# A change to a kernel

A Trainium2 kernel in raw Bass. Each change is traced through the code before it is run; then its result is given, and at the end why.

## The inputs

From the reference program:

~~~python
kernel_name = 'mk_recurrent_d2_jaxref_r4_5c9c62'
~~~

The reference program's inputs, by name, type and shape:

~~~text
L0_attn_x: float32 [8, 512, 256]
L0_attn_W_in: float32 [256, 64]
L0_attn_b_in: float32 [64]
L0_attn_W_gate: float32 [256, 256]
L0_attn_b_gate: float32 [256]
L0_attn_A: float32 [64, 64]
L0_attn_Bm: float32 [64, 64]
L0_attn_C: float32 [256, 64]
L0_attn_D: float32 [256, 64]
L0_attn_W_out: float32 [256, 256]
L0_attn_b_out: float32 [256]
L0_ffn_wf: float32 [256, 256]
L0_ffn_uf: float32 [256, 256]
L0_ffn_bf: float32 [256]
L0_ffn_wi: float32 [256, 256]
L0_ffn_ui: float32 [256, 256]
L0_ffn_bi: float32 [256]
L0_ffn_wc: float32 [256, 256]
L0_ffn_uc: float32 [256, 256]
L0_ffn_bc: float32 [256]
L0_ffn_wo: float32 [256, 256]
L0_ffn_uo: float32 [256, 256]
L0_ffn_bo: float32 [256]
L0_ffn_in_c: float32 [256]
L1_attn_W_key: float32 [256, 256]
L1_attn_W_query: float32 [256, 256]
L1_attn_W_value: float32 [256, 256]
L1_attn_W_proj: float32 [256, 256]
L1_ffn_prototypes: float32 [32, 256]
L1_ffn_B: float32 [32, 16, 256]
L1_ffn_A: float32 [32, 256, 16]
L1_ffn_bias: float32 [32, 256]
L1_ffn_temp: float32 []
~~~

## The kernel

This version passes the check below. Parts that the changes do not touch are left out, as marked.

~~~python
from contextlib import ExitStack
import concourse.bass as bass
from concourse import mybir
F32 = mybir.dt.float32
BF16 = mybir.dt.bfloat16
U32 = mybir.dt.uint32
ALU = mybir.AluOpType
ACT = mybir.ActivationFunctionType
AX = mybir.AxisListType
B, T, D = 8, 512, 256
ST = 64
P = 128
KT = D // P
NT = T // P
H, HD = 16, 16
# ... lines 16 to 21 stand in the diff
PAIRS = [(0, 0), (0, 1), (0, 2), (1, 0), (1, 1), (2, 0)]
BLOCKS = [(0, 3), (3, 2), (5, 1)]
KS = len(PAIRS) * HD
KM = KS + 2
# ... lines 26 to 29 left out
G = 4
GH = H // G
ROWS = [(3, 0, 1), (3, 1, 1), (3, 2, 1), (3, 3, 1), (2, 0, 1), (2, 1, 1), (2, 2, 1), (2, 3, 1), (1, 0, 2), (1, 2, 2),
        (0, 0, 4)]
SU = len(ROWS)
STEP_OF = (0, 0, 0, 1, 1, 2, 2, 3, 3, 4, 4)
TQ = 5 * GH // 2
TU = G * TQ
# ... lines 38 to 44 left out
        self.sem, self.per, self.step, self.credit = handle, per, step, credit
    def at(self, it, n):
        return it * (self.per * self.step) + (n * self.step + self.credit)
def two_layers(nc, a, out):
    ctx = ExitStack()
    with ctx:
        def sb(name, shape, dt=F32):
            return ctx.enter_context(nc.sbuf_tensor(name, shape, dt))
        def sem(name):
            return ctx.enter_context(nc.semaphore(name))
        def count(name, per, credit=1):
            return Count(sem(name), per, credit=credit)
# ... lines 57 to 63 stand in the diff
        qk_d = nc.dram_tensor("qk_d", (SPLIT, 2, HD, H, T), BF16, kind="Internal").ap()
        HU = sb("HU", [P, B, T])
# ... lines 66 to 74 left out
        ident = sb("ident", [P, P])
# ... lines 76 to 79 left out
        mhalf = sb("mhalf", [P, NT])
        eps = sb("eps", [P, NT])
# ... lines 82 to 90 left out
        K6 = sb("K6", [P, H, T], BF16)
        XT = sb("XT", [P, KT, T])
        GT = sb("GT", [P, KT, T])
        WX = sb("WX", [P, NT, D])
        X1 = sb("X1", [P, NT, D])
        XNB = sb("XNB", [P, NT, D])
        YS = sb("YS", [P, KT, T])
        SG = sb("SG", [P, NT, D])
        S1 = sb("S1", [P, NT, D])
        XT1 = sb("XT1", [P, KT, T])
        QF = sb("QF", [P, 2 * KT, T])
# ... lines 102 to 111 stand in the diff
        rst = sb("rst", [P, NT])
        mrs = sb("mrs", [P, NT])
# ... lines 114 to 124 left out
        wmt = sb("wmt", [P, NT, P])
# ... lines 126 to 128 left out
        AT = sb("AT", [P, NT, D])
# ... lines 130 to 145 left out
        w_in = part(KT, ST)
        w_ab = part(WIDE)
        w_gate = part(KT, D)
        w_x = part(3, KT, D)
        w_c = part(3, KT, D)
        w_wo = part(KT, D)
        w_uo = part(KT, D)
        b_in = part(1)
        b_z = part(4, KT)
        HB = part(2 * STEPS, B)
        XB = part(2, KT, HALF)
        CT = part(KT, T)
        c0 = part(KT)
        TG = part(3, KT, HALF)
# ... lines 160 to 166 stand in the diff
        HMT = part(NR // P, T)
        HM = part(T)
        VA = part(NT, H, 32)
        R1 = YS[:, :, :].rearrange("p a b -> p (a b)").rearrange("p (t o) -> p t o", t=NT)
        bo = OS[:, 0:D]
        HMS = (HM, QF[:, 3, :])
        AO = QF[:, 0:KT, :]
        PS = ctx.enter_context(nc.psum_tensor("PS", [P, 8, 512], F32))
# ... lines 175 to 177 left out
        const = sem("const")
        init = sem("init")
# ... lines 180 to 196 stand in the diff
        c_h = count("c_h", 2 * STEPS)
        c_z = count("c_z", 2 * 5)
        c_t = count("c_t", 2 * 8, 7)
        c_w = count("c_w", 2)
        c_c = count("c_c", 2 * 4, 5)
        c_hs = [count(f"c_hs{n}", n + 1) for n in range(2)]
        c_gs = dcount("c_gs", 2)
        c_ws = dcount("c_ws", 2)
# ... lines 205 to 211 left out
        l_xt, l_gt, l_wx, l_x, l_st = (dcount(n, 1) for n in ("l_xt", "l_gt", "l_wx", "l_x", "l_st"))
        x_n = count("x_n", NT)
        y_mm = count("y_mm", KT)
        y_v = count("y_v", KT)
        y_p = count("y_p", 2)
        g_h = count("g_h", 1)
        p_xn = count("p_xn", 1)
        p_hq = count("p_hq", 1)
        g_t = count("g_t", 3)
        p_sg = count("p_sg", 1)
        s_mm = count("s_mm", 2)
        s_v = count("s_v", 2)
        s_p = count("s_p", 2)
        n_st = count("n_st", 2 * NT)
        n_rs = count("n_rs", 2)
        n_mr = count("n_mr", 2)
        n_xn = count("n_xn", NT)
        n_x2 = count("n_x2", NT)
        n_tr = count("n_tr", KT)
        n_xt = count("n_xt", KT)
        q_mm = count("q_mm", 4)
        q_e = count("q_e", 4)
        q_r = count("q_r", 4)
        q_1 = count("q_1", 2)
        q_2 = count("q_2", 2)
        q_st = dcount("q_st", SPLIT)
        x_sv = dcount("x_sv", 1)
        x_ld = dcount("x_ld", 1)
        q_ld = [dcount(f"q_ld{n}", 2 * len(BLOCKS)) for n in range(G)]
        v_mm = count("v_mm", 2)
        v_e = count("v_e", 2)
        d_mm = count("d_mm", 1)
        d_v = count("d_v", 14)
        d_p = count("d_p", 1)
        d_e = count("d_e", 1)
        d_m = count("d_m", 2 * NT)
        m_mm = count("m_mm", G * SU)
        m_r = count("m_r", G * SU)
        m_t = count("m_t", G)
        m_a = count("m_a", G)
        m_h = count("m_h", G)
        m_ld = [dcount(f"m_ld{n}", 2) for n in range(G)]
        h_mm = count("h_mm", NT)
        h_v = count("h_v", NT)
        h_t = count("h_t", NT, 2)
        h_e = count("h_e", NT)
        w_t = count("w_t", 1)
        w_e = count("w_e", NT)
        e_mm = count("e_mm", 2)
        e_t = count("e_t", 2)
        e_v = count("e_v", 2)
        t_mm = count("t_mm", TU)
        t_e = count("t_e", TU, 2)
        o_mm = count("o_mm", G, 2)
        o_e = count("o_e", 4)
# ... lines 267 to 270 left out
        r_e = count("r_e", KT)
# ... lines 272 to 274 left out
        x_v = a["L0_attn_x"].rearrange("b (j p) d -> b p j d", p=P)
# ... lines 276 to 290 left out
        loads_b = [
            (w_uo, rows(a["uoT"])), (w_cd[0:ST, :], a["CT"]), (w_cd[ST:P, :], a["DT"]),
# ... lines 293 to 296 left out
            *((w_bias[j * NP:(j + 1) * NP, :], a["bias"]) for j in range(NT)),
            (bout[:, :], a["b_out"].partition_broadcast(P)), (bo[:, :], a["bo"].partition_broadcast(P)),
        ]
# ... lines 300 to 358 stand in the diff
                hold()
                sp.wait_ge(p_sg.sem, p_sg.at(b, 0))
                hold()
                sp.wait_ge(x_n.sem, x_n.at(b, 0))
# ... lines 363 to 369 stand in the diff
                sp.wait_ge(n_xn.sem, n_xn.at(b, 0))
                sp.dma_start(X1[:, :, :], x_v[bass.ds(b, 1)].rearrange("o p j d -> p (o j) d")).then_inc(l_x.sem, 16)
            def save_x1(b):
                sp.wait_ge(s_p.sem, s_p.at(b, 2))
                sp.dma_start(x1_d[bass.ds(b, 1)].rearrange("o p j d -> p (o j) d"), X1[:, :, :]
                             ).then_inc(x_sv.sem, 16)
# ... lines 376 to 395 left out
            def load_operands(b, g, after):
# ... lines 397 to 402 left out
                for at, n in BLOCKS:
                    first = PAIRS[at][0]
                    rows_of = slice(at * HD, (at + n) * HD)
# ... lines 406 to 425 left out
                    load_operands(b + 1, 0, True)
                    load_operands(b + 1, 1, True)
# ... lines 428 to 439 stand in the diff
            save_x1(0)
            load_rows(1)
# ... lines 442 to 445 left out
            stage0(0, True, first=True)
            with sp.Fori(0, B - 2) as b:
# ... lines 448 to 457 left out
            load_x1(B - 1, False)
            sp.wait_ge(z_o.sem, 16 * (B + 1))
# ... lines 460 to 466 stand in the diff
            g_.memset(negmask_t[:, :], 0.0).then_inc(const, 1)
            g_.memset(eps[:, :], EPS).then_inc(const, 1)
            g_.memset(halves[:, :], 0.5).then_inc(const, 1)
            g_.memset(mhalf[:, :], -0.5).then_inc(const, 1)
            g_.memset(minus[:, :], -1.0).then_inc(const, 1)
            g_.memset(half1[:, :], 0.5).then_inc(const, 1)
            g_.memset(ones[:, :], 1.0).then_inc(const, 1)
            g_.iota(iota[:, :], pattern=[[1, NP]], base=0, channel_multiplier=0,
                    allow_small_or_imprecise_dtypes=True).then_inc(const, 1)
            pool.wait_ge(const, 10)
            g_.affine_select(out=ident[:, :], in_=ident[:, :], compare_op=ALU.not_equal, fill=1.0, base=0,
                             pattern=[[-1, P]], channel_multiplier=1).then_inc(const, 1)
            g_.affine_select(out=negmask[:, :], in_=negmask[:, :], compare_op=ALU.is_ge, fill=-BIG, base=0,
                             pattern=[[-1, P]], channel_multiplier=1).then_inc(const, 1)
            g_.affine_select(out=negmask_t[:, :], in_=negmask_t[:, :], compare_op=ALU.is_ge, fill=-BIG, base=0,
# ... lines 482 to 498 stand in the diff
                at = b * (2 * STEPS) + n * STEPS
                pool.wait_ge(c_hs[n].sem, c_hs[n].at(b, 0))
                g_.tensor_copy(HB[ST:P, n * STEPS:(n + 1) * STEPS], place(HU, ST, P, at, STEPS)
                               ).then_inc(c_u[n].sem, 1)
            def keep_states(b, n, last=0):
                at = b * (2 * STEPS) + n * STEPS
                pool.wait_ge(c_u[1 - n].sem, c_u[1 - n].at(b, 1 if n == 0 else 2 - last))
                pool.wait_ge(c_h.sem, c_h.at(b, (n + 1) * STEPS))
                if n == 0:
                    g_.tensor_copy(place(HU, 0, ST, at, STEPS), HB[0:ST, 1:STEPS + 1]
                                   ).then_inc(c_hs[n].sem, 1)
                else:
                    g_.tensor_copy(place(HU, 0, ST, at, STEPS - 1), HB[0:ST, STEPS + 1:2 * STEPS]
                                   ).then_inc(c_hs[n].sem, 1)
# ... lines 513 to 526 stand in the diff
            pool.wait_ge(f_act, 1)
            pool.wait_ge(c_gs.sem, 16 * (2 * B + 1))
            pool.wait_ge(c_ws.sem, 16 * (2 * B + 1))
            g_.memset(VA[:, :, :, :], 0.0).then_inc(f_set, 1)
            pool.wait_ge(f_set, 1)
            g_.memset(VA[:, :, :, HD:HD + 1], 1.0).then_inc(f_set, 1)
            def add_final(b):
                pool.wait_ge(l_wx.sem, l_wx.at(b, 1))
# ... lines 535 to 597 left out
            with pool.Fori(0, B - 2) as b:
# ... lines 599 to 602 left out
            stage1(B - 2, True, False)
# ... lines 604 to 643 stand in the diff
                                     XB[:, n, k], k == 0, k == 1, c_z if m == k == 1 else None, 3, m))
                for j in range(2):
                    for k in range(KT):
                        work.append((PS[:, 4, j * D:(j + 1) * D], XB[:, n, k, j * P:(j + 1) * P], w_wo[:, k],
                                     k == 0, k == 1, c_z if j == k == 1 else None, 4, j))
                assert len(work) == STEPS
                pe.wait_ge(c_u[n].sem, c_u[n].at(b, 1))
                pe.wait_ge(c_x[n].sem, c_x[n].at(b, 1))
                for s, (o, lhs, rhs, first, last, done, z, m) in enumerate(work):
                    step = n * STEPS + s
                    pe.wait_ge(c_h.sem, c_h.at(b, step))
                    pe.matmul(PS[0:WIDE, 7, 0:B], w_ab, HB[:, step], start=True, stop=True
                              ).then_inc(c_mm.sem, 1)
                    if m == 0 and first:
                        if z < 3:
                            pe.wait_ge(c_t.sem, c_t.at(b, 8 * n - 8 + 2 * z + 2))
                        elif z == 3:
# ... lines 661 to 680 stand in the diff
            pe.wait_ge(ld_b, 16 * len(loads_b))
            pe.wait_ge(c_c.sem, 8 * B + c_c.credit)
            pe.wait_ge(c_t.sem, 16 * B + c_t.credit)
            for j in range(NT):
                for k in range(KT):
                    mm = pe.matmul(PS[:, j // 2, j % 2 * D:(j % 2 + 1) * D], CT[:, k, j * P:(j + 1) * P],
                                   w_uo[:, k], start=(k == 0), stop=(k == KT - 1))
            mm.then_inc(f_pe, 1)
# ... lines 689 to 698 left out
            def leave(b, n):
# ... lines 700 to 703 left out
                for j in (2 * n, 2 * n + 1):
                    for k in range(KT):
                        mm = pe.matmul(tokens(6, j), YS[:, k, j * P:(j + 1) * P], w_out[:, k],
                                       start=(k == 0), stop=(k == KT - 1))
                mm.then_inc(s_mm.sem, 1)
            def normal_turn(b):
                pe.wait_ge(v_e.sem, v_e.at(b - 1, 2))
                pe.wait_ge(n_xn.sem, n_xn.at(b, NT))
                for k in range(KT):
                    for j in range(NT):
                        mm = pe.transpose(PS[:, 6 + k, j * P:(j + 1) * P], S1[:, j, k * P:(k + 1) * P],
                                          ident[:, :])
                    mm.then_inc(n_tr.sem, 1)
            def query_key(b, n):
# ... lines 718 to 721 left out
                for k in range(KT):
                    mm = pe.matmul(PS[:, 6 + n % 2, :], w_qk[:, n // 2, k, n % 2 * P:(n % 2 + 1) * P],
# ... lines 724 to 969 left out
            project(B - 1, 1)
# ... lines 971 to 998 stand in the diff
                    nxt = (step + 1) % (2 * STEPS)
                    if s == 0:
                        act.wait_ge(c_hs[n].sem, c_hs[n].at(b, 0))
                    s_.activation(HB[0:ST, nxt], PS[0:ST, 7, 0:B], ACT.Tanh).then_inc(c_h.sem, 1)
                    if s in tasks:
                        z, m = tasks[s]
                        if m == 0:
                            act.wait_ge(c_z.sem, c_z.at(b, 5 * n + z + 1))
                            if z < 3:
                                act.wait_ge(c_c.sem, c_c.at(b, 4 * n))
                            else:
                                act.wait_ge(c_gs.sem, c_gs.at(b, n))
                        dst = TG[:, z, m] if z < 3 else GS[:, m]
# ... lines 1012 to 1020 stand in the diff
            def normal_again(b, half):
                if half == 0:
                    act.wait_ge(l_st.sem, l_st.at(b, 1))
# ... lines 1024 to 1031 stand in the diff
                    s_.activation(WX[:, :, :], WX[:, :, :], ACT.Tanh).then_inc(g_t.sem, 1)
                elif n == 1:
                    act.wait_ge(g_t.sem, g_t.at(b, 1))
                    act.wait_ge(s_p.sem, s_p.at(b, 0))
                    act.wait_ge(n_x2.sem, n_x2.at(b, 0))
                    s_.activation(SG[:, :, :], WX[:, :, :], ACT.Tanh, scale=0.5).then_inc(g_t.sem, 1)
                else:
                    act.wait_ge(g_t.sem, g_t.at(b, 2))
# ... lines 1040 to 1045 left out
            def normalise(b, upto):
                act.wait_ge(n_mr.sem, n_mr.at(b, 2))
                for j in range(upto):
                    s_.activation(S1[:, j], X1[:, j], ACT.Identity, scale=rst[:, j:j + 1],
                                  bias=mrs[:, j:j + 1]).then_inc(n_xn.sem, 1)
# ... lines 1051 to 1220 left out
            take_heads(B - 1, 0)
            store(B - 1)
# ... lines 1223 to 1229 stand in the diff
                v_.memset(scratch[:, :], 0.0)
            v_.memset(HB[0:ST, 0], 0.0)
            v_.memset(w_ab[:, ST:], 0.0).then_inc(init, 1)
            def aggregate(st, b, base, parts, to):
                dve.wait_ge(st.sem, st.at(b, base + NT))
# ... lines 1235 to 1257 stand in the diff
            dve.wait_ge(temps, 1)
            v_.tensor_scalar(ntemp[:, :], atemp[:, :], 0.1, None, ALU.max).then_inc(init, 1)
            dve.wait_ge(init, 4)
# ... lines 1261 to 1270 stand in the diff
                v_.scalar_tensor_tensor(out=CA, in0=TG[:, 1], scalar=1.0, in1=TG[:, 2], op0=ALU.add,
                                        op1=ALU.mult).then_inc(c_c.sem, 1)
                dve.wait_ge(c_c.sem, c_c.at(b, 4 * n + 2))
                v_.tensor_tensor(c, c, CA, ALU.add).then_inc(c_c.sem, 1)
                dve.wait_ge(c_c.sem, c_c.at(b, 4 * n + 3))
                v_.tensor_scalar(c, c, 0.5, None, ALU.mult).then_inc(c_c.sem, 1)
# ... lines 1277 to 1285 stand in the diff
                               QF[:, n, :].rearrange("p (k h d) -> p k d h", k=KT, h=H)).then_inc(w_p, 1)
            dve.wait_ge(f_pe, 1)
            v_.tensor_copy(p2[:, :], PS[:, 5, 0:NP]).then_inc(f_p2, 1)
            for n in range(2):
                v_.tensor_tensor(UC[:, 2 * n:2 * n + 2], PS[:, n, :].rearrange("p (j d) -> p j d", d=D),
                                 bo[:, :].unsqueeze(1).to_broadcast([P, 2, D]), ALU.add).then_inc(f_e, 1)
# ... lines 1292 to 1315 left out
            def last(b, c):
# ... lines 1317 to 1581 left out
~~~

## The check

Each version is built for the chip and then run in the instruction-level simulator with its race detector on. The run must end, and the outputs must be finite and agree with the reference within bounds. A version can fail by a data race, a semaphore race, a deadlock, NaN or inf, wrong values, a read of memory that it has not written, or a refusal by the build. The simulator fills memory that was never written with NaN and refuses most reads of bytes that still belong to an earlier tile.

## Change 1, to the kernel above

~~~diff
--- before.py
+++ after.py
@@ -16,6 +16,7 @@
 NP, RANK = 32, 16
 NR = NP * RANK
 HALF = T // 2
+HT = NT // 2
 STEPS = T // B // 2
 EPS = 1e-5
 SPLIT = 3
@@ -57,7 +58,7 @@
         def dcount(name, per):
             return Count(sem(name), per, step=16, credit=16)
         xt_d = nc.dram_tensor("xt_d", (B, P, KT, T), F32, kind="Internal").ap()
-        st_d = nc.dram_tensor("st_d", (B, P, 2, NT), F32, kind="Internal").ap()
+        st_d = nc.dram_tensor("st_d", (B, P, 2 * NT), F32, kind="Internal").ap()
         gt_d = nc.dram_tensor("gt_d", (B, P, KT, T), F32, kind="Internal").ap()
         wx_d = nc.dram_tensor("wx_d", (B, P, NT, D), F32, kind="Internal").ap()
         x1_d = nc.dram_tensor("x1_d", (B, P, NT, D), F32, kind="Internal").ap()
@@ -102,10 +103,11 @@
         QB = sb("QB", [P, SPLIT, 2 * KT, T], BF16)
         OS = sb("OS", [P, T])
         SG2 = sb("SG2", [P, NT, D])
-        sst = sb("sst", [P, 2, 2, NT])
-        stb = sb("stb", [P, 2, NT])
-        amv = sb("amv", [P, 2, NT, 2])
-        abn = sb("abn", [P, 2, NT, 6])
+        sst = sb("sst", [P, B, 2, NT])
+        est = sb("est", [P, 2, 2, HT])
+        stb = sb("stb", [P, 2 * NT])
+        amv = sb("amv", [P, B, HT, 2])
+        abn = sb("abn", [P, B, HT, 6])
         minus = sb("minus", [P, NT])
         bnst = sb("bnst", [P, NT, 6])
         mv = sb("mv", [P, NT, 2])
@@ -160,7 +162,10 @@
         GS = part(KT, HALF)
         WS = part(2, D)
         CA = part(KT, HALF)
-        xin, xnp, xtp = (X1, SG2), (SG, S1), (XT1, YS)
+        xin = [x[:, n * HT:(n + 1) * HT] for x in (X1, SG2, XNB, WX) for n in range(2)]
+        xnp = [x[:, n * HT:(n + 1) * HT] for x in (SG, S1) for n in range(2)]
+        xtp = [XB[:, n] for n in range(2)] + [x[:, :, n * HALF:(n + 1) * HALF] for x in (XT1, YS, XT) for n in range(2)]
+        xtl = xtp[2:4]
         ptsq = SG2[:, 0, 0:KT * NP].rearrange("p (a b) -> p a b", b=NP)
         used[0] = 0
         PR = part(2, 4, PW)
@@ -180,17 +185,28 @@
         temps = sem("temps")
         act_init = sem("act_init")
         carried = sem("carried")
-        a_x = [dcount(f"a_x{s}", 1) for s in range(2)]
-        a_st = count("a_st", 2 * (NT + NT))
-        a_rs = count("a_rs", 2 * 2)
-        a_mr = count("a_mr", 2 * 2)
-        a_xn = count("a_xn", 2)
-        a_tr = count("a_tr", 2 * KT)
-        a_xt = count("a_xt", 2 * KT)
-        a_u = count("a_u", 2)
-        a_ue = count("a_ue", 2)
-        a_sx = [dcount(f"a_sx{s}", 1) for s in range(2)]
-        a_ss = [dcount(f"a_ss{s}", 1) for s in range(2)]
+        a_x = [sem(f"a_x{i}") for i in range(B)]
+        a_st = sem("a_st")
+        a_rs = sem("a_rs")
+        a_mr = sem("a_mr")
+        a_xn = sem("a_xn")
+        a_tr = sem("a_tr")
+        a_xt = sem("a_xt")
+        a_u = sem("a_u")
+        a_ue = sem("a_ue")
+        a_sx = sem("a_sx")
+        b_x = [dcount(f"b_x{e}", 1) for e in range(2)]
+        b_st = count("b_st", 2 * 2 * HT)
+        b_rs = count("b_rs", 2 * 2)
+        b_mr = count("b_mr", 2 * 2)
+        b_sc = count("b_sc", 2)
+        b_xn = count("b_xn", 2)
+        b_tr = count("b_tr", 2, 2)
+        b_xt = count("b_xt", 2)
+        b_u = count("b_u", 2)
+        b_ue = count("b_ue", 2)
+        b_sx = [dcount(f"b_sx{e}", 1) for e in range(2)]
+        a_ss = sem("a_ss")
         c_x = [dcount(f"c_x{n}", 1) for n in range(2)]
         c_u = [count(f"c_u{n}", 1) for n in range(2)]
         c_mm = count("c_mm", 2 * STEPS)
@@ -300,59 +316,78 @@
         block = ctx.enter_context(nc.Block())
         @block.sync
         def _(sp):
-            for s in (*a_x, *a_sx, *a_ss, *c_x, c_gs, c_ws, l_xt, l_gt, l_wx, l_x, l_st, q_st, x_sv,
+            for s in (*b_x, *b_sx, *c_x, c_gs, c_ws, l_xt, l_gt, l_wx, l_x, l_st, q_st, x_sv,
                       x_ld, *q_ld, *m_ld, z_o):
                 sp.sem_inc(s.sem, s.credit)
-            def load_input(g, s):
-                sp.dma_start(xin[s][:, :, :], x_v[bass.ds(g * 2 + s, 1)].rearrange("o p j d -> p (o j) d")
-                             ).then_inc(a_x[s].sem, 16)
-            def prepass(g, more):
-                for s in range(2):
-                    sp.wait_ge(a_xn.sem, a_xn.at(g, s + 1))
-                    if more:
-                        load_input(g + 1, s)
-                for s in range(2):
-                    sp.wait_ge(a_xt.sem, a_xt.at(g, KT * (s + 1)))
-                    sp.dma_start(xt_d[bass.ds(g * 2 + s, 1)].rearrange("o p k t -> p (o k) t"), xtp[s][:, :, :]
-                                 ).then_inc(a_sx[s].sem, 16)
-                    sp.wait_ge(a_mr.sem, a_mr.at(g, 2 * (s + 1)))
-                    sp.dma_start(st_d[bass.ds(g * 2 + s, 1)].rearrange("o p c j -> p (o c) j"), sst[:, s]
-                                 ).then_inc(a_ss[s].sem, 16)
-            for s in range(2):
-                load_input(0, s)
+            for n in range(2):
+                sp.sem_inc(c_x[n].sem, 16)
+            def hold():
+                sp.sem_inc(carried, 1)
+            def load_late(it, e):
+                sp.dma_start(xin[e], x_v[bass.ds(2 * it + e, 1), :, HT:].rearrange("o p j d -> p (o j) d")
+                             ).then_inc(b_x[e].sem, 16)
+            def save_late(it, e):
+                sp.wait_ge(b_xt.sem, b_xt.at(it, e + 1))
+                hold()
+                sp.dma_start(xt_d[bass.ds(2 * it + e, 1), :, :, HALF:].rearrange("o p k t -> p (o k) t"), xtl[e]
+                             ).then_inc(b_sx[e].sem, 16)
+            def load_half(it, e, late):
+                sp.dma_start(XB[:, e], xt_d[bass.ds(2 * it + e, 1), :, :, late * HALF:(late + 1) * HALF]
+                             .rearrange("o p k t -> p (o k) t")).then_inc(c_x[e].sem, 16)
+            def save_half(it, e, late):
+                at = it + late * (B // 2)
+                sp.wait_ge(c_t.sem, c_t.at(at, 8 * (e + 1)))
+                hold()
+                sp.dma_start(gt_d[bass.ds(2 * it + e, 1), :, :, late * HALF:(late + 1) * HALF]
+                             .rearrange("o p k t -> p (o k) t"), GS).then_inc(c_gs.sem, 16)
+                sp.wait_ge(c_w.sem, c_w.at(at, e + 1))
+                hold()
+                sp.dma_start(wx_d[bass.ds(2 * it + e, 1), :, late * HT:(late + 1) * HT]
+                             .rearrange("o p j d -> p (o j) d"), WS).then_inc(c_ws.sem, 16)
             for dst, src in loads_in:
                 sp.dma_start(dst, src).then_inc(ld_in, 16)
+            for i in range(B):
+                sp.dma_start(xin[i], x_v[i, :, 0:HT]).then_inc(a_x[i], 16)
             for dst, src in loads:
                 sp.dma_start(dst, src).then_inc(ld_w, 16)
-            with sp.Fori(0, B // 2 - 1) as g:
-                prepass(g, True)
-            prepass(B // 2 - 1, False)
-            for s in (*a_sx, *a_ss):
-                sp.wait_ge(s.sem, 16 * (B // 2 + 1))
-            sp.wait_ge(a_ue.sem, B + 1)
-            def load_half(b, n):
-                sp.dma_start(XB[:, n], xt_d[bass.ds(b, 1), :, :, n * HALF:(n + 1) * HALF]
-                             .rearrange("o p k t -> p (o k) t")).then_inc(c_x[n].sem, 16)
-            def save_half(b, n):
-                sp.wait_ge(c_t.sem, c_t.at(b, 8 * (n + 1)))
-                sp.dma_start(gt_d[bass.ds(b, 1), :, :, n * HALF:(n + 1) * HALF]
-                             .rearrange("o p k t -> p (o k) t"), GS).then_inc(c_gs.sem, 16)
-                sp.wait_ge(c_w.sem, c_w.at(b, n + 1))
-                sp.dma_start(wx_d[bass.ds(b, 1), :, 2 * n:2 * n + 2]
-                             .rearrange("o p j d -> p (o j) d"), WS).then_inc(c_ws.sem, 16)
-            load_half(0, 0)
-            load_half(0, 1)
+            for i in range(B):
+                if i == 2:
+                    sp.wait_ge(a_xn, 2)
+                    for e in range(2):
+                        load_late(0, e)
+                sp.wait_ge(a_xt, i + 1)
+                sp.dma_start(xt_d[i, :, :, 0:HALF], xtp[i]).then_inc(a_sx, 16)
             for dst, src in loads_b:
                 sp.dma_start(dst, src).then_inc(ld_b, 16)
-            with sp.Fori(0, B - 1) as b:
-                save_half(b, 0)
-                sp.wait_ge(c_z.sem, c_z.at(b, 5))
-                load_half(b + 1, 0)
-                save_half(b, 1)
-                sp.wait_ge(c_z.sem, c_z.at(b, 10))
-                load_half(b + 1, 1)
-            def hold():
-                sp.sem_inc(carried, 1)
+            sp.wait_ge(a_sx, 16 * B)
+            def pair(it, late, more):
+                at = it + late * (B // 2)
+                for e in range(2):
+                    if not late:
+                        if more:
+                            sp.wait_ge(b_xn.sem, b_xn.at(it, e + 1))
+                            hold()
+                            load_late(it + 1, e)
+                        save_late(it, e)
+                    save_half(it, e, late)
+                    sp.wait_ge(c_z.sem, c_z.at(at, 5 * (e + 1)))
+                    hold()
+                    if more:
+                        load_half(it + 1, e, late)
+                    else:
+                        load_half(0, e, 1)
+            with sp.Fori(0, B // 2 - 1) as it:
+                pair(it, 0, True)
+            for e in range(2):
+                sp.wait_ge(b_sx[e].sem, b_sx[e].at(B // 2 - 1, 0))
+            pair(B // 2 - 1, 0, False)
+            for e in range(2):
+                sp.wait_ge(b_sx[e].sem, b_sx[e].at(B // 2, 0))
+            sp.wait_ge(b_sc.sem, b_sc.at(B // 2, 0))
+            sp.dma_start(st_d.rearrange("b p c -> p b c"), sst[:, :, :, :].rearrange("p b c j -> p b (c j)")
+                         ).then_inc(a_ss, 16)
+            with sp.Fori(0, B // 2 - 1) as it:
+                pair(it, 1, True)
             def load_gates(b):
                 one = bass.ds(b, 1)
                 sp.wait_ge(y_p.sem, y_p.at(b, 0))
@@ -363,7 +398,7 @@
                 sp.dma_start(XT[:, :, :], xt_d[one].rearrange("o p k t -> p (o k) t")).then_inc(l_xt.sem, 16)
                 sp.dma_start(GT[:, :, :], gt_d[one].rearrange("o p k t -> p (o k) t")).then_inc(l_gt.sem, 16)
                 sp.dma_start(WX[:, :, :], wx_d[one].rearrange("o p j d -> p (o j) d")).then_inc(l_wx.sem, 16)
-                sp.dma_start(stb[:, :, :], st_d[one].rearrange("o p c j -> p (o c) j")).then_inc(l_st.sem, 16)
+                sp.dma_start(stb[:, :], st_d[one].rearrange("o p c -> p (o c)")).then_inc(l_st.sem, 16)
             def load_rows(b):
                 sp.wait_ge(x_sv.sem, x_sv.at(b, 0))
                 hold()
@@ -428,12 +463,13 @@
             def stage3(b, more):
                 if more:
                     load_operands(b + 1, 2, True)
-            sp.wait_ge(c_gs.sem, c_gs.at(1, 0))
-            sp.wait_ge(c_ws.sem, c_ws.at(1, 0))
+            sp.wait_ge(c_gs.sem, c_gs.at(B // 2 + 1, 0))
+            sp.wait_ge(c_ws.sem, c_ws.at(B // 2 + 1, 0))
+            sp.wait_ge(a_ss, 16)
             load_gates(0)
             load_rows(0)
-            save_half(B - 1, 0)
-            save_half(B - 1, 1)
+            save_half(B // 2 - 1, 0, 1)
+            save_half(B // 2 - 1, 1, 1)
             sp.wait_ge(c_gs.sem, 16 * (2 * B + 1))
             sp.wait_ge(c_ws.sem, 16 * (2 * B + 1))
             load_gates(1)
@@ -460,7 +496,7 @@
         @block.gpsimd
         def _(pool):
             g_ = nc.gpsimd
-            for s in (a_rs, a_mr, n_mr, y_p, s_p, p_xn, p_hq, p_sg, n_rs, d_p, *c_u, *c_hs):
+            for s in (b_rs, b_mr, b_sc, n_mr, y_p, s_p, p_xn, p_hq, p_sg, n_rs, d_p, *c_u, *c_hs):
                 pool.sem_inc(s.sem, s.credit)
             g_.memset(ident[:, :], 0.0).then_inc(const, 1)
             g_.memset(negmask[:, :], 0.0).then_inc(const, 1)
@@ -482,17 +518,28 @@
                              pattern=[[1, P]], channel_multiplier=-1).then_inc(const, 1)
             pool.wait_ge(const, 13)
             g_.tensor_copy(identb[:, :], ident[:, :]).then_inc(const, 1)
-            with pool.Fori(0, B // 2) as g:
-                for s in range(2):
-                    pool.wait_ge(a_st.sem, a_st.at(g, 2 * NT * (s + 1)))
-                    pool.wait_ge(a_ss[s].sem, a_ss[s].at(g, 0))
-                    g_.tensor_tensor(sst[:, s, 0], amv[:, s, :, 1], eps[:, :], ALU.add).then_inc(a_rs.sem, 1)
-                    pool.wait_ge(a_rs.sem, a_rs.at(g, 2 * s + 1))
-                    g_.tensor_tensor(sst[:, s, 0], sst[:, s, 0], mhalf[:, :], ALU.pow).then_inc(a_rs.sem, 1)
-                    g_.tensor_tensor(sst[:, s, 1], amv[:, s, :, 0], minus[:, :], ALU.mult).then_inc(a_mr.sem, 1)
-                    pool.wait_ge(a_rs.sem, a_rs.at(g, 2 * s + 2))
-                    pool.wait_ge(a_mr.sem, a_mr.at(g, 2 * s + 1))
-                    g_.tensor_tensor(sst[:, s, 1], sst[:, s, 1], sst[:, s, 0], ALU.mult).then_inc(a_mr.sem, 1)
+            for i in range(B):
+                pool.wait_ge(a_st, 2 * HT * (i + 1))
+                g_.tensor_tensor(sst[:, i, 0, 0:HT], amv[:, i, :, 1], eps[:, 0:HT], ALU.add).then_inc(a_rs, 1)
+                g_.tensor_tensor(sst[:, i, 1, 0:HT], amv[:, i, :, 0], minus[:, 0:HT], ALU.mult).then_inc(a_mr, 1)
+                pool.wait_ge(a_rs, 2 * i + 1)
+                g_.tensor_tensor(sst[:, i, 0, 0:HT], sst[:, i, 0, 0:HT], mhalf[:, 0:HT], ALU.pow).then_inc(a_rs, 1)
+                pool.wait_ge(a_rs, 2 * i + 2)
+                pool.wait_ge(a_mr, 2 * i + 1)
+                g_.tensor_tensor(sst[:, i, 1, 0:HT], sst[:, i, 1, 0:HT], sst[:, i, 0, 0:HT], ALU.mult
+                                 ).then_inc(a_mr, 1)
+            def late_deviations(it, e):
+                pool.wait_ge(b_st.sem, b_st.at(it, 2 * HT * (e + 1)))
+                g_.tensor_tensor(est[:, e, 0], amv[:, e, :, 1], eps[:, 0:HT], ALU.add).then_inc(b_rs.sem, 1)
+                g_.tensor_tensor(est[:, e, 1], amv[:, e, :, 0], minus[:, 0:HT], ALU.mult).then_inc(b_mr.sem, 1)
+                pool.wait_ge(b_rs.sem, b_rs.at(it, 2 * e + 1))
+                g_.tensor_tensor(est[:, e, 0], est[:, e, 0], mhalf[:, 0:HT], ALU.pow).then_inc(b_rs.sem, 1)
+                pool.wait_ge(b_rs.sem, b_rs.at(it, 2 * e + 2))
+                pool.wait_ge(b_mr.sem, b_mr.at(it, 2 * e + 1))
+                g_.tensor_tensor(est[:, e, 1], est[:, e, 1], est[:, e, 0], ALU.mult).then_inc(b_mr.sem, 1)
+                pool.wait_ge(b_mr.sem, b_mr.at(it, 2 * e + 2))
+                g_.tensor_copy(sst[:, bass.ds(2 * it + e, 1), :, HT:].rearrange("p o c j -> p (o c) j"), est[:, e]
+                               ).then_inc(b_sc.sem, 1)
             def place(half, lo, hi, at, n):
                 return half[lo:hi, :, bass.ds(at, n)].rearrange("p b s -> p s b")
             def give_inputs(b, n):
@@ -513,14 +560,26 @@
                     pool.wait_ge(c_hs[n].sem, c_hs[n].at(b, 1))
                     g_.tensor_copy(place(HU, 0, ST, at + STEPS - 1, 1), HB[0:ST, 0:1]
                                    ).then_inc(c_hs[n].sem, 1)
-            pool.wait_ge(a_ue.sem, B + 1)
-            pool.wait_ge(a_mr.sem, 2 * B + 1)
+            pool.wait_ge(a_ue, B)
+            pool.wait_ge(a_mr, 2 * B)
             for n in range(2):
                 give_inputs(0, n)
-            with pool.Fori(0, B - 1) as b:
+            with pool.Fori(0, B // 2) as it:
+                pool.wait_ge(c_u[1].sem, c_u[1].at(it, 1))
+                late_deviations(it, 0)
+                pool.wait_ge(b_sc.sem, b_sc.at(it, 1))
+                keep_states(it, 0)
+                pool.wait_ge(c_hs[0].sem, c_hs[0].at(it, 1))
+                late_deviations(it, 1)
+                pool.wait_ge(b_sc.sem, b_sc.at(it, 2))
+                pool.wait_ge(b_ue.sem, b_ue.at(it, 2))
+                give_inputs(it + 1, 0)
+                keep_states(it, 1)
+                give_inputs(it + 1, 1)
+            with pool.Fori(B // 2, B - 1) as it:
                 for n in range(2):
-                    keep_states(b, n)
-                    give_inputs(b + 1, n)
+                    keep_states(it, n)
+                    give_inputs(it + 1, n)
             for n in range(2):
                 keep_states(B - 1, n, 1)
             pool.wait_ge(f_pe, 1)
@@ -604,40 +663,55 @@
             stage2(B - 2, True)
         @block.tensor
         def _(pe):
-            for s in (a_tr, a_u, c_mm, c_z, y_mm, s_mm, n_tr, q_mm, v_mm, d_mm, m_mm, m_t, h_mm, h_t, w_t,
+            for s in (b_tr, b_u, c_mm, c_z, y_mm, s_mm, n_tr, q_mm, v_mm, d_mm, m_mm, m_t, h_mm, h_t, w_t,
                       e_mm, t_mm, o_mm, o_t, r_t, z_mm):
                 pe.sem_inc(s.sem, s.credit)
             pe.wait_ge(ld_in, 16 * len(loads_in))
             pe.wait_ge(const, 14)
-            with pe.Fori(0, B // 2) as g:
-                for s in range(2):
-                    pe.wait_ge(a_xn.sem, a_xn.at(g, s + 1))
-                    pe.wait_ge(a_xt.sem, a_xt.at(g, 0))
-                    for k in range(KT):
-                        for j in range(NT):
-                            mm = pe.transpose(PS[:, 2 * s + k, j * P:(j + 1) * P],
-                                              xnp[s][:, j, k * P:(k + 1) * P], ident[:, :])
-                        mm.then_inc(a_tr.sem, 1)
-                for s in range(2):
-                    pe.wait_ge(a_ue.sem, a_ue.at(g, 0))
-                    pe.wait_ge(a_xt.sem, a_xt.at(g, KT * (s + 1)))
-                    for k in range(KT):
-                        mm = pe.matmul(PS[ST:P, 4 + s, :], w_in[:, k], xtp[s][:, k], start=(k == 0),
-                                       stop=(k == KT - 1))
-                    mm.then_inc(a_u.sem, 1)
+            def turn_rows(bank, rows_of, done):
+                for k in range(KT):
+                    for j in range(HT):
+                        mm = pe.transpose(PS[:, bank, k * HALF + j * P:k * HALF + (j + 1) * P],
+                                          rows_of[:, j, k * P:(k + 1) * P], ident[:, :])
+                mm.then_inc(done, 1)
+            def project_in(bank, turned_rows, done):
+                for k in range(KT):
+                    mm = pe.matmul(PS[ST:P, bank, 0:HALF], w_in[:, k], turned_rows[:, k], start=(k == 0),
+                                   stop=(k == KT - 1))
+                mm.then_inc(done, 1)
+            for i in range(B + 1):
+                if i < B:
+                    pe.wait_ge(a_xn, i + 1)
+                    if i >= 4:
+                        pe.wait_ge(a_xt, i - 3)
+                    turn_rows(i % 4, xnp[i % 4], a_tr)
+                if i:
+                    pe.wait_ge(a_xt, i)
+                    if i >= 3:
+                        pe.wait_ge(a_ue, i - 2)
+                    project_in(4 + (i - 1) % 2, xtp[i - 1], a_u)
             pe.wait_ge(init, 2)
             pe.wait_ge(ld_w, 16 * len(loads))
-            def half(b, n):
+            def late_turn(it, e):
+                pe.wait_ge(b_xn.sem, b_xn.at(it, e + 1))
+                pe.wait_ge(b_xt.sem, b_xt.at(it, e))
+                turn_rows(5, xnp[e], b_tr.sem)
+            def late_project(it, e):
+                pe.wait_ge(b_xt.sem, b_xt.at(it, e + 1))
+                pe.wait_ge(b_ue.sem, b_ue.at(it, e))
+                project_in(6, xtl[e], b_u.sem)
+            def half(b, n, late, it):
                 work = []
-                for z in range(3):
-                    for m in range(KT):
-                        o = PS[:, z, m * HALF:(m + 1) * HALF]
-                        w = slice(m * P, (m + 1) * P)
-                        for k in range(KT):
-                            work.append((o, w_x[:, z, k, w], XB[:, n, k], k == 0, False, None, z, m))
-                        for k in range(KT):
-                            work.append((o, w_c[:, z, k, w], CT[:, k, n * HALF:(n + 1) * HALF], False,
-                                         k == KT - 1, c_z if m == k == 1 else None, z, m))
+                gates = [(z, m) for z in range(3) for m in range(KT)]
+                for z, m in gates:
+                    for k in range(KT):
+                        work.append((PS[:, z, m * HALF:(m + 1) * HALF], w_x[:, z, k, m * P:(m + 1) * P],
+                                     XB[:, n, k], m == k == 0, False, None, z, m))
+                for z, m in gates:
+                    for k in range(KT):
+                        work.append((PS[:, z, m * HALF:(m + 1) * HALF], w_c[:, z, k, m * P:(m + 1) * P],
+                                     CT[:, k, late * HALF:(late + 1) * HALF], False, k == KT - 1,
+                                     c_z if m == k == 1 else None, z, m))
                 for m in range(KT):
                     for k in range(KT):
                         work.append((PS[:, 3, m * HALF:(m + 1) * HALF], w_gate[:, k, m * P:(m + 1) * P],
@@ -661,20 +735,25 @@
                             pe.wait_ge(c_t.sem, c_t.at(b, 8 * n))
                         else:
                             pe.wait_ge(c_w.sem, c_w.at(b, n))
-                    if z == 0 and m == 0 and not first and s == KT:
-                        pe.wait_ge(c_c.sem, c_c.at(b, 4 * n - 4))
-                    mm = pe.matmul(o, lhs, rhs, start=first, stop=last)
+                    if s == len(gates) * KT:
+                        pe.wait_ge(c_c.sem, c_c.at(b, 4 * n))
+                    mm = pe.matmul(o, lhs, rhs, start=first, stop=last, skip_group_check=True)
                     if done:
                         mm.then_inc(done.sem, 1)
+                    if not late and s == 14:
+                        late_turn(it, n)
+                    if not late and s == 19:
+                        late_project(it, n)
             for n in range(2):
                 pe.wait_ge(c_u[n].sem, c_u[n].at(0, 1))
                 pe.wait_ge(c_x[n].sem, c_x[n].at(0, 1))
             for n in range(LEAD):
                 pe.matmul(PS[:, 6, :], ident[:, :], XB[:, n % 2].rearrange("p k t -> p (k t)"),
                           start=True, stop=True)
-            with pe.Fori(0, B) as b:
-                half(b, 0)
-                half(b, 1)
+            for late in range(2):
+                with pe.Fori(0, B // 2) as it:
+                    for n in range(2):
+                        half(it + late * (B // 2), n, late, it)
             pe.wait_ge(init, 3)
             for k in range(KT):
                 pe.matmul(PS[:, 5, 0:NP], ones[:, :], ptsq[:, k], start=(k == 0), stop=(k == KT - 1))
@@ -971,28 +1050,33 @@
         @block.scalar
         def _(act):
             s_ = nc.scalar
-            for s in (a_xt, c_h, c_t, g_t, n_x2, n_xt, q_e, q_1, d_e, h_e, e_t, t_e, o_e, r_e, x_n, a_ue, g_h, m_a, n_xn,
+            for s in (b_xt, b_ue, c_h, c_t, g_t, n_x2, n_xt, q_e, q_1, d_e, h_e, e_t, t_e, o_e, r_e, x_n, g_h, m_a, n_xn,
                       w_e):
                 act.sem_inc(s.sem, s.credit)
             act.wait_ge(ld_in, 16 * len(loads_in))
-            with act.Fori(0, B // 2) as g:
-                for s in range(2):
-                    act.wait_ge(a_u.sem, a_u.at(g, 0))
-                    act.wait_ge(a_sx[s].sem, a_sx[s].at(g, 0))
-                    for k in range(KT):
-                        act.wait_ge(a_tr.sem, a_tr.at(g, KT * s + k + 1))
-                        s_.copy(xtp[s][:, k], PS[:, 2 * s + k, :]).then_inc(a_xt.sem, 1)
-                for s in range(2):
-                    act.wait_ge(a_u.sem, a_u.at(g, s + 1))
-                    s_.activation(HU[ST:P, bass.ds(g * 2 + s, 1), :].rearrange("p o t -> p (o t)"),
-                                  PS[ST:P, 4 + s, :], ACT.Identity, bias=b_in[ST:P, 0:1]).then_inc(a_ue.sem, 1)
+            for i in range(B + 1):
+                if i < B:
+                    act.wait_ge(a_tr, i + 1)
+                    s_.copy(xtp[i], PS[:, i % 4, :].rearrange("p (k t) -> p k t", k=KT)).then_inc(a_xt, 1)
+                if i:
+                    act.wait_ge(a_u, i)
+                    s_.activation(HU[ST:P, i - 1, 0:HALF], PS[ST:P, 4 + (i - 1) % 2, 0:HALF], ACT.Identity,
+                                  bias=b_in[ST:P, 0:1]).then_inc(a_ue, 1)
             act.wait_ge(ld_w, 16 * len(loads))
             s_.mul(b_z[:, 0:2], b_z[:, 0:2], 0.5).then_inc(act_init, 1)
             s_.mul(b_z[:, 3], b_z[:, 3], 0.5).then_inc(act_init, 1)
             act.wait_ge(act_init, 2)
-            tasks = {10: (0, 0), 12: (0, 1), 18: (1, 0), 20: (1, 1), 26: (2, 0), 28: (2, 1),
-                     30: (3, 0), 31: (3, 1)}
-            def half(b, n):
+            tasks = {17: (0, 0), 19: (0, 1), 21: (1, 0), 23: (1, 1), 25: (2, 0), 27: (2, 1),
+                     29: (3, 0), 31: (3, 1)}
+            def take_turned(it, e):
+                act.wait_ge(b_tr.sem, b_tr.at(it, e + 1))
+                act.wait_ge(b_sx[e].sem, b_sx[e].at(it, 0))
+                s_.copy(xtl[e], PS[:, 5, :].rearrange("p (k t) -> p k t", k=KT)).then_inc(b_xt.sem, 1)
+            def take_inputs(it, e):
+                act.wait_ge(b_u.sem, b_u.at(it, e + 1))
+                s_.activation(HU[ST:P, bass.ds(2 * it + e, 1), HALF:].rearrange("p o t -> p (o t)"),
+                              PS[ST:P, 6, 0:HALF], ACT.Identity, bias=b_in[ST:P, 0:1]).then_inc(b_ue.sem, 1)
+            def half(b, n, late, it):
                 for s in range(STEPS):
                     step = n * STEPS + s
                     act.wait_ge(c_mm.sem, c_mm.at(b, step + 1))
@@ -1012,9 +1096,15 @@
                         s_.activation(dst, PS[:, z, m * HALF:(m + 1) * HALF], ACT.Tanh,
                                       bias=b_z[:, z, m:m + 1], scale=(1.0 if z == 2 else 0.5)
                                       ).then_inc(c_t.sem, 1)
-            with act.Fori(0, B) as b:
-                half(b, 0)
-                half(b, 1)
+                    if not late and s == 16:
+                        take_turned(it, n)
+                    if not late and s == 22:
+                        take_inputs(it, n)
+            act.wait_ge(a_sx, 16 * B)
+            for late in range(2):
+                with act.Fori(0, B // 2) as it:
+                    for n in range(2):
+                        half(it + late * (B // 2), n, late, it)
             act.wait_ge(c_h.sem, 2 * STEPS * B + 1)
             act.wait_ge(c_t.sem, 16 * B + c_t.credit)
             act.sem_inc(f_act, 1)
@@ -1024,8 +1114,8 @@
                     act.wait_ge(l_x.sem, l_x.at(b, 1))
                     act.wait_ge(s_v.sem, s_v.at(b, 0))
                 for j in (2 * half, 2 * half + 1):
-                    s_.activation(XNB[:, j], X1[:, j], ACT.Identity, scale=stb[:, 0, j:j + 1],
-                                  bias=stb[:, 1, j:j + 1]).then_inc(x_n.sem, 1)
+                    s_.activation(XNB[:, j], X1[:, j], ACT.Identity, scale=stb[:, j:j + 1],
+                                  bias=stb[:, NT + j:NT + j + 1]).then_inc(x_n.sem, 1)
             def hidden(b, n):
                 if n == 0:
                     act.wait_ge(p_hq.sem, p_hq.at(b, 1))
@@ -1223,7 +1313,7 @@
         @block.vector
         def _(dve):
             v_ = nc.vector
-            for s in (a_st, a_xn, c_w, c_c, n_st, q_r, q_2, v_e, d_v, d_m, m_r, m_h, h_v,
+            for s in (b_st, b_xn, c_w, c_c, n_st, q_r, q_2, v_e, d_v, d_m, m_r, m_h, h_v,
                       e_v, o_r, o_v, z_v, y_v, s_v):
                 dve.sem_inc(s.sem, s.credit)
             def hold():
@@ -1235,23 +1325,28 @@
                 hold()
                 for j in range(NT):
                     v_.bn_aggr(to[:, j], parts[:, j]).then_inc(st.sem, 1)
-            with dve.Fori(0, B // 2) as g:
-                for s in range(2):
-                    dve.wait_ge(a_x[s].sem, a_x[s].at(g, 1))
-                    dve.wait_ge(a_mr.sem, a_mr.at(g, 0))
-                    for j in range(NT):
-                        v_.bn_stats(abn[:, s, j], xin[s][:, j]).then_inc(a_st.sem, 1)
-                    aggregate(a_st, g, 2 * NT * s, abn[:, s], amv[:, s])
-                for s in range(2):
-                    dve.wait_ge(a_rs.sem, a_rs.at(g, 2 * (s + 1)))
-                    dve.wait_ge(a_tr.sem, a_tr.at(g, 0))
-                    for j in range(NT):
-                        mm = v_.tensor_scalar(xnp[s][:, j], xin[s][:, j], amv[:, s, j, 0:1],
-                                              sst[:, s, 0, j:j + 1], ALU.subtract, ALU.mult)
-                    mm.then_inc(a_xn.sem, 1)
+            def normalise_early(i):
+                dve.wait_ge(a_rs, 2 * (i + 1))
+                if i >= 4:
+                    dve.wait_ge(a_tr, i - 3)
+                for j in range(HT):
+                    mm = v_.tensor_scalar(xnp[i % 4][:, j], xin[i][:, j], amv[:, i, j, 0:1],
+                                          sst[:, i, 0, j:j + 1], ALU.subtract, ALU.mult)
+                mm.then_inc(a_xn, 1)
+            for i in range(B + 1):
+                if i < B:
+                    dve.wait_ge(a_x[i], 16)
+                    for j in range(HT):
+                        v_.bn_stats(abn[:, i, j], xin[i][:, j]).then_inc(a_st, 1)
+                    dve.wait_ge(a_st, 2 * HT * i + HT)
+                    hold()
+                    for j in range(HT):
+                        v_.bn_aggr(amv[:, i, j], abn[:, i, j]).then_inc(a_st, 1)
+                if i:
+                    normalise_early(i - 1)
             dve.wait_ge(ld_w, 16 * len(loads))
             v_.tensor_copy(CT, c0.unsqueeze(2).to_broadcast([P, KT, T])).then_inc(init, 1)
-            dve.wait_ge(a_tr.sem, 2 * KT * (B // 2) + 1)
+            dve.wait_ge(a_tr, B)
             v_.tensor_tensor(ptsq, w_pt[:, :, :], w_pt[:, :, :], ALU.mult).then_inc(init, 1)
             v_.scalar_tensor_tensor(out=atemp[:, :], in0=ntemp[:, :], scalar=-1.0, in1=ntemp[:, :],
                                     op0=ALU.mult, op1=ALU.max).then_inc(temps, 1)
@@ -1261,10 +1356,23 @@
             v_.reciprocal(ntemp[:, :], ntemp[:, :]).then_inc(init, 1)
             dve.wait_ge(init, 5)
             v_.tensor_scalar(ntemp[:, :], ntemp[:, :], -1.0, None, ALU.mult).then_inc(init, 1)
-            v_.memset(K6[KS:P, :, :], 1.0).then_inc(init, 1)
-            v_.memset(wmt[:, :, :], 0.0).then_inc(init, 1)
-            def half(b, n):
-                c = CT[:, :, n * HALF:(n + 1) * HALF]
+            def normalise_late(it, e):
+                dve.wait_ge(b_x[e].sem, b_x[e].at(it, 1))
+                dve.wait_ge(b_mr.sem, b_mr.at(it, 2 * e))
+                for j in range(HT):
+                    v_.bn_stats(abn[:, e, j], xin[e][:, j]).then_inc(b_st.sem, 1)
+                dve.wait_ge(b_st.sem, b_st.at(it, 2 * HT * e + HT))
+                hold()
+                for j in range(HT):
+                    v_.bn_aggr(amv[:, e, j], abn[:, e, j]).then_inc(b_st.sem, 1)
+                dve.wait_ge(b_rs.sem, b_rs.at(it, 2 * (e + 1)))
+                dve.wait_ge(b_tr.sem, b_tr.at(it, e - 1))
+                for j in range(HT):
+                    mm = v_.tensor_scalar(xnp[e][:, j], xin[e][:, j], amv[:, e, j, 0:1],
+                                          est[:, e, 0, j:j + 1], ALU.subtract, ALU.mult)
+                mm.then_inc(b_xn.sem, 1)
+            def half(b, n, late):
+                c = CT[:, :, late * HALF:(late + 1) * HALF]
                 dve.wait_ge(c_t.sem, c_t.at(b, 8 * n + 6))
                 v_.scalar_tensor_tensor(out=c, in0=TG[:, 0], scalar=1.0, in1=c, op0=ALU.add, op1=ALU.mult
                                         ).then_inc(c_c.sem, 1)
@@ -1277,9 +1385,15 @@
                 dve.wait_ge(c_z.sem, c_z.at(b, 5 * n + 5))
                 dve.wait_ge(c_ws.sem, c_ws.at(b, n))
                 v_.tensor_copy(WS, PS[:, 4, :].rearrange("p (j d) -> p j d", d=D)).then_inc(c_w.sem, 1)
-            with dve.Fori(0, B) as b:
-                half(b, 0)
-                half(b, 1)
+            with dve.Fori(0, B // 2) as it:
+                for n in range(2):
+                    normalise_late(it, n)
+                    half(it, n, 0)
+            v_.memset(K6[KS:P, :, :], 1.0).then_inc(init, 1)
+            v_.memset(wmt[:, :, :], 0.0).then_inc(init, 1)
+            with dve.Fori(B // 2, B) as it:
+                for n in range(2):
+                    half(it, n, 1)
             dve.wait_ge(ld_b, 16 * len(loads_b))
             for n in range(2):
                 v_.tensor_copy(w_qk[:, n].rearrange("p k (d h) -> p k d h", h=H),
~~~

### Trace

1. Hunks in order.
 - `HT = 2`. `st_d` becomes `(B, P, 2*NT)`. `sst` [P,8,2,4], new `est` [P,2,2,2], `stb` [P,8], `amv` [P,8,2,2], `abn` [P,8,2,6].
 - `xin` is eight halves of X1, SG2, XNB, WX. `xnp` is four halves of SG, S1. `xtp` is XB[:,0..1] plus halves of XT1, YS, XT. `xtl` is the XT1 halves.
 - Semaphores: plain `a_*`, counted `b_*`.
 - SP: early loads and saves, `pair`, one `st_d` write, a new save order.
 - Pool: early statistics unrolled, `late_deviations`, split loops.
 - PE: `turn_rows` in banks 0-3 then 5, `project_in` in banks 4-5 then 6, reordered gate work.
 - ACT: copies, tasks moved, `take_turned`, `take_inputs`.
 - DVE: `normalise_early`, `normalise_late`, `half` on `late` columns, two memsets moved.

2. Space and semaphores. Growth is sst 192 B, est 32 B, amv 64 B and abn 192 B, 480 B per partition in all, which is small; the total cannot be formed. Semaphores go from 14 to 31 in this group. The visible list comes to about 135 with room for the omitted ones, and the Trainium skill's overview gives 256 per core. Closed.

3. Early DVE and Pool. Round i adds two `bn_stats` and two `bn_aggr` to `a_st`. The DVE wait is 4i+2 and the Pool wait `2 * HT * (i + 1)` is 4i+4; i=0 gives 2 and 4, i=7 gives 30 and 32, each the exact sum so far. Pool raises `a_rs` to 2i+2 before the next add can issue, since it waits on `2 * i + 2`. `normalise_early(i)` waits for the same number. The mean it reads as a scalar came from `bn_aggr` on DVE; Pool waited on `a_st` before raising `a_rs`, so that read is ordered by semaphore and not by DRAIN. Closed.

4. Early PE and ACT. Turn i writes bank i%4. For i=4, `a_xt >= 1` covers copy 0 of bank 0; for i=7, `a_xt >= 4` covers copy 3. DVE reuses `xnp[i % 4]` at i=4 after `a_tr >= 1`. Project index p=i-1 uses bank 4+p%2; at i=3, `a_ue >= 1` frees bank 4. PE's turn i needs only DVE, and ACT's copy i precedes its wait for project i-1, so no cycle appears. SP saves `xtp[i]` after `a_xt >= i+1`, with all eight saves waited together at 128. Closed.

5. Is `c_x` right without a first load? Credit 16 plus `sp.sem_inc(c_x[n].sem, 16)` gives 32, which is `at(0, 1)`. The bytes in XB are ACT's copies 0 and 1, and PE waited for `a_xt` up to 8. The overwrite by `load_half` follows `sp.wait_ge(a_sx, 16 * B)` and `c_z.at(at, 5 * (e + 1))`, the last XB read being among the first four matmul groups of that count. Closed.

6. Work list: 12 w_x + 12 w_c + 4 gate + 4 w_wo = 32 = STEPS. `c_z` gets 3+1+1 = 5 per half. In bank z only m=k=0 starts. The start clears bits across the whole bank, as the Trainium skill's PSUM page states, so m=1,k=0 overwrites columns 256-511 and k=1 accumulates. The w_c matmuls later add to set bits. Does another start hit banks 0-2 in between? Step matmuls use bank 7, the late turn bank 5 and the late project bank 6; none does.

7. Gate timing. z=0 finishes at s=15 and ACT takes it at 17; z=1 at 19, taken at 21; z=2 at 23, taken at 25; z=3 at 27, taken at 29. Refilling bank z in the next half waits `8 * n - 8 + 2 * z + 2`, the previous half's two reads. Bank 4 is guarded by `c_w`. No overlap.

8. CT now carries state between adjacent halves. PE at s=12 waits `c_c.at(b, 4 * n)`, the previous four operations. DVE's first operation reads `c` written by its own earlier `tensor_scalar`. This same-engine RAW needs a wait or an explicit drain, and a semaphore chain gives it: DVE waits `c_t 8n+6`, and ACT waited `c_c.at(b, 4 * n)` before that tanh. Closed. Batch order for early columns is 2it+n = 0..7, then the same for late columns, which preserves the recurrence per column.

9. Late statistics. At it=0,e=0, `load_late` follows `a_xn >= 2`, so X1's early reads are over. DVE waits `b_x` at 32. Overwriting `amv[:, 0]` must follow Pool's early mean read: DVE saw `a_rs >= 16`, and Pool passed `a_mr >= 13` before issuing round 7. `est[:, e]` is rewritten only after the `b_sc` waits and after `b_st` of a later DVE turn; the VectorE queue is strict FIFO. `xnp[e]` reuse waits `b_tr.at(it, e - 1)`: at (0,0) that is 1, at (1,0) it is 3, which is credit 2 plus turn 0. That is exactly the needed turn.

10. Late PE and ACT. Bank 5 was read by ACT for early project 7; PE passes `c_u`, which Pool raised after `a_ue >= B`. Next turns wait `b_xt.at(it, e)`. Bank 6 waits `b_ue.at(it, e)`. `xtl[e]` is rewritten after `b_sx[e].at(it, 0)`, and PE's read is covered because `take_inputs` waited for `b_u`. At it=0 the old XT1 save is covered by `act.wait_ge(a_sx, 16 * B)`.

11. Cycle test. Pool (it,0): deviations 0, then `keep_states` needs c_h 32, requiring PE and ACT half 0 and, for PE's late turn, DVE's `normalise_late(it, 0)`, which waits for deviations 0, issued before. Deviations 1 need DVE after `half(it, 0)`, whose `c_ws` comes from an earlier save. PE half 1 reaches s=14 without Pool, since `give_inputs(it, 1)` was already done. Pool then waits `b_ue.at(it, 2)`, raised at ACT s=22, needing only deviations 1. `keep_states(it, 1)` follows `give_inputs(it + 1, 0)`, as its `c_u[0]` wait demands. At it=3 the inputs at time 256 need every late HU write: eight plus the credit, 9 = `b_ue.at(3, 2)`. No cycle.

12. SP. `load_half(0, e, 1)` reads xt_d[0..1] late, saved at it=0; the wait `b_sx[e].at(3, 0)` = 64 is credit plus three saves. Later ones follow 80. `b_sc.at(4, 0)` = 9 completes `sst` before its DMA; early columns are ordered by Pool's `a_mr` wait. Columns c*4+j match `stb[:, j]` and `stb[:, NT + j]`. `load_gates(0)` waits `c_gs.at(5, 0)`, ten saves, including both halves of batches 0 and 1. X1's later reload follows `b_xt`, hence `b_xn`.

13. Moved memsets still reach `init` 7 and 8, after the early loop. Printed PE waits are only 2 and 3. Readers of K6 and wmt stand in omitted lines, so nothing is guessed. `ptsq` overwrites SG2 after DVE's own reads and before init 3. The new Pool operands are all SBUF, and `sst` with `o` of size one merges (2*4 = 8).

14. Weighing: no fault was found. The riskiest access is the adjacent-half reuse of CT, closed by `pe.wait_ge(c_c.sem, c_c.at(b, 4 * n))` and ACT's matching wait. Next is Pool's read of late HU, closed by `b_ue.at(it, 2)`. The forecast is a pass; what remains open is omitted code and the unformed space total.

Verdict before the run: it passes the check (chance of passing: 84 in 100).

### Result

The version passed the check. It also gave the right result on a Trainium2 chip.

## Why change 1 passed

A near version failed with a data race:

~~~text
RaceCondition: Serialization hazard (Pool instruction with Q7 core 0 reading SBUF partitions 64-79 then Pool instruction with Q7 core 4 reading SBUF partitions 64-79): the earlier instruction is Pool instruction #53 and engine Pool is only synchronized with Pool instructions through #51 when the current instruction issues; two Q7 cores both reading, or both writing, the same 16 SBUF partitions at the same time can corrupt data and hang the Pool engine (seen on trn2 hardware). Make the Pool engine wait for the earlier instruction's completion before it issues the current one.
Earlier instruction:
[cut]
~~~

From that version to this one (the hunks that bear on the fault; 6 others are left out):

~~~diff
--- before.py
+++ after.py
@@ -561,7 +566,11 @@
                 give_inputs(0, n)
             with pool.Fori(0, B // 2) as it:
+                pool.wait_ge(c_u[1].sem, c_u[1].at(it, 1))
                 late_deviations(it, 0)
+                pool.wait_ge(b_sc.sem, b_sc.at(it, 1))
                 keep_states(it, 0)
+                pool.wait_ge(c_hs[0].sem, c_hs[0].at(it, 1))
                 late_deviations(it, 1)
+                pool.wait_ge(b_sc.sem, b_sc.at(it, 2))
                 pool.wait_ge(b_ue.sem, b_ue.at(it, 2))
                 give_inputs(it + 1, 0)
~~~

The most fragile place is the Pool loop. It now mixes operands that start at partition 64 with operands that cover all 128 partitions. `give_inputs` writes `HB[ST:P, ...]` from `place(HU, ST, P, ...)`, so its core 0 serves partitions 64-79. `late_deviations` works on all 128 partitions of `amv`, `eps` and `est`, so core 4 serves 64-79. The message names exactly this: core 0, then core 4, both reading 64-79. The pair is likely `give_inputs(0, 1)` and the first add of `late_deviations(0, 0)`.

The near version had no wait on Pool's own completion between them; the `b_st` wait that opens `late_deviations` counts DVE work. In this one `pool.wait_ge(c_u[1].sem, c_u[1].at(it, 1))` asks for 2 at it=0: the credit plus the completion of `give_inputs(0, 1)`.

The opposite change of start comes before `give_inputs(it + 1, 0)`. There `b_sc.at(it, 2)` waits for the full-width copy; `b_ue` counts ACT work and does not cover that copy.

The deciding rule is the message's: two Pool instructions whose different cores read the same 16 partitions need a completion wait. The Trainium skill's GPSIMD page adds that Pool program order is no barrier between cores.

The trace in hindsight. The forecast was right, but no step asked which Q7 cores touch partitions 64-79, the risk the near run exposed; step 11 traced the Pool order only for cycles and for the late HU data, and step 9 used the `b_sc` waits only for `est`. Step 6 soundly closed the zero-region question. Step 4 is false at "PE's turn i needs only DVE": for i >= 4 it also waits for `a_xt` to reach i-3, an ACT count, and no cycle follows because that copy is four rounds older. Step 5 is false at "the last XB read being among the first four matmul groups": `w_wo` matmuls read XB in the fifth group, and the wait for `5 * (e + 1)` covers it. The pass settles the space doubt of step 2 and the omitted readers of step 13 for this check.

To carry over. When Pool instructions that start at partition 64 are interleaved with full-width ones, check at each change of start partition that Pool waits for its own earlier instruction's completion, even if the two share no data.
